# Moving the stores of the B matrices to DRAM from the sync queue to the GpSimd queue

A Trainium2 kernel in raw Bass, reviewed for correctness before it was run.

## The reference

~~~python
import numpy as np
import jax
import jax.numpy as jnp
def _softmax(x, axis=-1):
    return jax.nn.softmax(x, axis=axis)
def _gelu(x):
    return jax.nn.gelu(x, approximate=True)
def _silu(x):
    return jax.nn.silu(x)
def _sigmoid(x):
    return jax.nn.sigmoid(x)
def _layernorm(x, axis=-1, eps=1e-05):
    m = jnp.mean(x, axis=axis, keepdims=True)
    v = jnp.var(x, axis=axis, keepdims=True)
    return (x - m) / jnp.sqrt(v + eps)
def _scatter_add(tgt, idx, src, axis=0):
    return tgt.at[idx].add(src)
def _segment_sum(src, seg, n):
    return jax.ops.segment_sum(src, seg, n)
kernel_name = 'mk_cond_resid_d2_seqx_r2_a2378c'
def setup_inputs(seed: int=0):
    np.random.seed(seed)
    _w = jnp.asarray
    def _rec_inputs():
        import jax
        import jax.numpy as jnp
        _rk = jax.random.key(seed)
        x = -7.109e-05 + 0.9999 * jax.random.normal(jax.random.fold_in(_rk, 1), (128, 128, 2048), jnp.float32)
        _lenS = 128 - jax.random.randint(jax.random.fold_in(_rk, 7), (128,), 0, max(1, 128 // 4) + 1, jnp.int32)
        _lenS2 = 128 - jax.random.randint(jax.random.fold_in(_rk, 8), (128,), 0, max(1, 128 // 4) + 1, jnp.int32)
        itok_B_0_15 = jax.random.randint(jax.random.fold_in(_rk, 11), (128,), 0, 16, jnp.int32)
        itok_B_8_3872 = jax.random.randint(jax.random.fold_in(_rk, 12), (128,), 8, 3873, jnp.int32)
        return (x, itok_B_0_15, itok_B_8_3872)
    x, itok_B_0_15, itok_B_8_3872 = _rec_inputs()
    def _L0_cond_setup():
        import jax, jax.numpy as jnp
        import numpy as np
        NUM_CONDITIONS = 16
        IN_CH = 128
        OUT_CH = 128
        B = 64
        T = 2048
        key = jax.random.key(seed)
        k_x, k_w, k_c = jax.random.split(key, 3)
        x = jax.random.normal(k_x, (B, IN_CH, T), dtype=jnp.float32)
        bound = float(np.sqrt(6.0 / IN_CH))
        weights = jax.random.uniform(k_w, (NUM_CONDITIONS, IN_CH, OUT_CH), dtype=jnp.float32, minval=-bound, maxval=bound)
        condition = jax.random.randint(k_c, (B,), 0, NUM_CONDITIONS, dtype=jnp.int64)
        return {'x': x, 'weights': weights, 'condition': condition}
    _L0_cond_all = _L0_cond_setup()
    _L0_cond_in = {k: v for k, v in _L0_cond_all.items() if k in ('weights',)}
    del _L0_cond_all
    def _L1_cond_setup():
        import math
        import jax, jax.numpy as jnp
        import numpy as np
        H, N, B, L = (128, 64, 16, 2048)
        DT_MIN, DT_MAX = (0.001, 0.1)
        def _get_kernel(log_dt, C, log_A_real, A_imag, length):
            Cc = C[..., 0] + 1j * C[..., 1]
            dt = jnp.exp(log_dt)
            A = -jnp.exp(log_A_real) + 1j * A_imag
            dtA = A * dt[:, None]
            P = dtA[:, :, None] * jnp.arange(length, dtype=jnp.float32)
            Cs = Cc * (jnp.exp(dtA) - 1.0) / A
            K = 2.0 * jnp.einsum('hn,hnl->hl', Cs, jnp.exp(P)).real
            return K
        key = jax.random.key(seed)
        ks = jax.random.split(key, 6)
        u = jax.random.normal(ks[0], (B, H, L), dtype=jnp.float32)
        length = jax.random.randint(ks[1], (B,), 0, L)
        log_dt = jax.random.uniform(ks[2], (H,), dtype=jnp.float32) * (math.log(DT_MAX) - math.log(DT_MIN)) + math.log(DT_MIN)
        C = jax.random.normal(ks[3], (H, N, 2), dtype=jnp.float32)
        log_A_real = jnp.log(0.5 * jnp.ones((H, N), dtype=jnp.float32))
        A_imag = math.pi * jnp.broadcast_to(jnp.arange(N, dtype=jnp.float32), (H, N))
        D = jax.random.normal(ks[4], (H,), dtype=jnp.float32)
        return {'u': u, 'length': length, 'log_dt': log_dt, 'C': C, 'log_A_real': log_A_real, 'A_imag': A_imag, 'D': D}
    _L1_cond_all = _L1_cond_setup()
    _L1_cond_in = {k: v for k, v in _L1_cond_all.items() if k in ('log_dt', 'C', 'log_A_real', 'A_imag', 'D')}
    del _L1_cond_all
    return {'x': x, 'itok_B_0_15': itok_B_0_15, 'itok_B_8_3872': itok_B_8_3872, 'L0_cond_weights': _L0_cond_in['weights'], 'L1_cond_log_dt': _L1_cond_in['log_dt'], 'L1_cond_C': _L1_cond_in['C'], 'L1_cond_log_A_real': _L1_cond_in['log_A_real'], 'L1_cond_A_imag': _L1_cond_in['A_imag'], 'L1_cond_D': _L1_cond_in['D']}
def reference(x, itok_B_0_15, itok_B_8_3872, L0_cond_weights, L1_cond_log_dt, L1_cond_C, L1_cond_log_A_real, L1_cond_A_imag, L1_cond_D):
    import jax
    import jax.numpy as jnp
    def _L0_cond_ref(x, weights, condition):
        import jax, jax.numpy as jnp
        import numpy as np
        NUM_CONDITIONS = 16
        IN_CH = 128
        OUT_CH = 128
        B = 64
        T = 2048
        W = weights[condition]
        return jnp.einsum('bct,bcd->bdt', x, W)
    def _L1_cond_ref(u, length, log_dt, C, log_A_real, A_imag, D):
        import math
        import jax, jax.numpy as jnp
        import numpy as np
        H, N, B, L = (128, 64, 16, 2048)
        DT_MIN, DT_MAX = (0.001, 0.1)
        def _get_kernel(log_dt, C, log_A_real, A_imag, length):
            Cc = C[..., 0] + 1j * C[..., 1]
            dt = jnp.exp(log_dt)
            A = -jnp.exp(log_A_real) + 1j * A_imag
            dtA = A * dt[:, None]
            P = dtA[:, :, None] * jnp.arange(length, dtype=jnp.float32)
            Cs = Cc * (jnp.exp(dtA) - 1.0) / A
            K = 2.0 * jnp.einsum('hn,hnl->hl', Cs, jnp.exp(P)).real
            return K
        Bq, Hq, Lq = u.shape
        mask = (jnp.arange(Lq) < length[:, None]).astype(u.dtype)
        u_m = u * mask[:, None, :]
        kernel = _get_kernel(log_dt, C, log_A_real, A_imag, Lq)
        n = 2 * Lq
        k_f = jnp.fft.rfft(kernel, n=n)
        u_f = jnp.fft.rfft(u_m, n=n)
        y = jnp.fft.irfft(u_f * k_f, n=n)[..., :Lq]
        y = y + u_m * D[:, None]
        return y * mask[:, None, :]
    x = x + _L0_cond_ref(x, L0_cond_weights, itok_B_0_15)
    x = x + _L1_cond_ref(x, itok_B_8_3872, L1_cond_log_dt, L1_cond_C, L1_cond_log_A_real, L1_cond_A_imag, L1_cond_D)
    return x
_drawn_inputs = setup_inputs
def setup_inputs(seed=0):
    import zlib
    import numpy as np
    out = dict(_drawn_inputs(seed))
    spreads = {'L1_cond_log_A_real': (-0.6931471824645996, 0.2)}
    factors = {}
    for name, (base, spread) in spreads.items():
        noise = np.random.default_rng([zlib.crc32(name.encode()), seed]).standard_normal(out[name].shape)
        drawn = base * np.exp(spread * noise) if base else spread * noise
        out[name] = jnp.asarray(drawn.astype(out[name].dtype))
    for name, factor in factors.items():
        out[name] = (out[name] * factor).astype(out[name].dtype)
    return out
~~~

## The kernel before

This version passed the check below.

Parts that the change does not touch are left out, as marked.

~~~python
import concourse.bass as bass
from concourse import mybir
from contextlib import ExitStack
B, H, T = 128, 128, 2048
P = 128
N = 64
NCOND = 16
CHUNK = 256
NSEG = 2
SEG = T // NSEG
NCH = SEG // CHUNK
NBLK = SEG // P
BANK = 512
NQ = SEG // BANK
SLOTS = 4
GROUPS = H // SLOTS
AHEAD = 4
ROWS_FIRST = B + AHEAD
SETUP = 2, 4, 19, 20, 28, 29
ROW_GROUPS = (B - AHEAD) // SLOTS
PAD = 1024
PIECE = 256
COPIES = 16
KROW = P + CHUNK
ROUND = 12582912.0
LOG2E = 1.4426950408889634
LN2 = (0.693359375, -2.12194440e-4)
TWO_PI = (6.28125, 1.9350051879882812e-3, 3.019915981956752e-7)
INV_2PI = 0.15915494309189535
SIN_SCALE = 6.283185
EXP_POLY = [1 / 5040, 1 / 720, 1 / 120, 1 / 24, 1 / 6, 0.5, 1.0, 1.0]
HIGH, LOW = 17, 16
NEXP = HIGH + LOW
NTRIG = 2 * NEXP
COL_P1, COL_P2, COL_Q1, COL_Q2 = 0, HIGH, 2 * HIGH, 2 * HIGH + LOW
COL_M, COL_R, COL_DP = NTRIG, NTRIG + 2, NTRIG + 4
NCOL = NTRIG + 5
HS = 16
C_EYE, C_SWAP, C_ONES, C_TAU, C_OFF, C_EXP, C_DELTA = 0, 128, 256, 384, 384 + NTRIG, 384 + 2 * NTRIG, 384 + 2 * NTRIG + NEXP
NCONST = C_DELTA + CHUNK
def s4d_program(nc, x, cond, length, weights, log_dt, c_in, log_a_real, a_imag, d_in, const_in, out):
    fp32, fp32r, int32, uint8 = mybir.dt.float32, mybir.dt.float32r, mybir.dt.int32, mybir.dt.uint8
    ALU = mybir.AluOpType
    ACT = mybir.ActivationFunctionType
    x1_dram = [nc.dram_tensor(f"x1_scratch{i}", (B, H * SEG + PAD), fp32, kind="Internal").ap() for i in range(NSEG)]
    k_dram = nc.dram_tensor("k_scratch", (H, COPIES, 3 * KROW), fp32, kind="Internal").ap()
    b_dram = nc.dram_tensor("b_scratch", (H, P, 4 * P), fp32, kind="Internal").ap()
    edge_dram = nc.dram_tensor("edge_scratch", (H, P, B), fp32, kind="Internal").ap()
    ctx = ExitStack()
    with ctx:
        def sb(name, shape, dt=fp32):
            return ctx.enter_context(nc.sbuf_tensor(name, shape, dt))
        def sem(name):
            return ctx.enter_context(nc.semaphore(name))
        views = ExitStack()
        tile_r = [views.enter_context(nc.sbuf_tensor(f"tile_r{i}", [P, SEG], fp32r)) for i in range(SLOTS)]
# ... lines 57 to 87 left out
        ck = [sb(f"ck{i}", [P, 2], fp32r) for i in range(SLOTS)]
        b_mat = [sb(f"b_mat{i}", [P, 2, 2, P], fp32r) for i in range(SLOTS)]
        b_hi, b_lo = [b[:, 0, :, :] for b in b_mat], [b[:, 1, :, :] for b in b_mat]
        k_rows = [sb(f"k_rows{i}", [COPIES, 3, KROW]) for i in range(2)]
        toep = [sb(f"toep{i}", [P, P]) for i in range(SLOTS)]
# ... lines 93 to 99 left out
        def early(name, shape):
            return set_up.enter_context(nc.sbuf_tensor(name, shape, fp32))
# ... lines 102 to 121 left out
        bank = [ctx.enter_context(nc.psum_tensor(f"bank{i}", [P, BANK], fp32)) for i in range(8)]
# ... lines 123 to 144 left out
        turned_done = sem("turned_done")
        turned_kept = sem("turned_kept")
        sin_arg = sem("sin_arg")
        sin_done = sem("sin_done")
        decay_done = sem("decay_done")
        x1_loaded = [sem(f"x1_loaded{i}") for i in range(SLOTS)]
        x2_stored = [sem(f"x2_stored{i}") for i in range(SLOTS)]
        par_ready = sem("par_ready")
        e_ready = sem("e_ready")
        mats_ready = sem("mats_ready")
        gen_made = sem("gen_made")
        b_half = sem("b_half")
        b_stored = [sem(f"b_stored{i}") for i in range(SLOTS)]
        b_loaded = [sem(f"b_loaded{i}") for i in range(SLOTS)]
        b_ready = sem("b_ready")
        e_half = sem("e_half")
        e_split = sem("e_split")
        k_made = sem("k_made")
        k_half = sem("k_half")
        k_ready = sem("k_ready")
        ck_split = sem("ck_split")
        halves_made = sem("halves_made")
        k_stored = [sem(f"k_stored{i}") for i in range(2)]
        toep_loaded = [sem(f"toep_loaded{i}") for i in range(SLOTS)]
        edge_saved = [sem(f"edge_saved{i}") for i in range(2)]
        edge_loaded = [sem(f"edge_loaded{i}") for i in range(2)]
        u_made = sem("u_made")
        u_half = sem("u_half")
        u_ready = sem("u_ready")
        s_made = sem("s_made")
        s_ready = sem("s_ready")
        s_half = sem("s_half")
        s_split = sem("s_split")
        y_made = sem("y_made")
        y_seen = sem("y_seen")
        y_taken = sem("y_taken")
        def exp_steps(eng, link, dst, work, work_i):
            v, k, r, p = work
            link(eng.tensor_scalar(v, v, -87.0, 88.0, ALU.max, ALU.min))
            link(eng.tensor_scalar(k, v, LOG2E, ROUND, ALU.mult, ALU.add))
            link(eng.tensor_scalar(k, k, -ROUND, None, ALU.add))
            link(eng.tensor_scalar(r, k, -LN2[0], None, ALU.mult))
            link(eng.tensor_tensor(r, r, v, ALU.add))
            link(eng.tensor_scalar(v, k, -LN2[1], None, ALU.mult))
            link(eng.tensor_tensor(r, r, v, ALU.add))
            link(eng.tensor_scalar(work_i, k, 127.0, float(2 ** 23), ALU.add, ALU.mult))
            link(eng.tensor_scalar(p, r, EXP_POLY[0], EXP_POLY[1], ALU.mult, ALU.add))
            for c in EXP_POLY[2:]:
                link(eng.tensor_tensor(p, p, r, ALU.mult))
                link(eng.tensor_scalar(p, p, c, None, ALU.add))
            link(eng.tensor_tensor(dst, p, work_i.bitcast(fp32), ALU.mult))
        def row_groups(eng, group, *setup):
            group(0)
            for first, last, share in zip((1,) + SETUP, SETUP + (GROUPS,), setup + (None,)):
                with eng.Fori(first, last) as g:
                    group(g)
                if share:
                    share()
            for g in range(GROUPS, ROWS_FIRST // SLOTS):
                group(g)
        def channel_groups(eng, group):
            group(0, 0, True)
            with eng.Fori(1, ROW_GROUPS - 1) as g:
                group(g, 0, True)
            group(ROW_GROUPS - 1, 0, True)
            for g in range(ROW_GROUPS, GROUPS):
                group(g, 0, False)
            with eng.Fori(GROUPS, NSEG * GROUPS - 1) as g:
                group(g, 1, False)
            group(NSEG * GROUPS - 1, 1, False)
        def later(g, j, seg, d):
            k, gd = g * SLOTS + (j + d), g + (j + d) // SLOTS
            if isinstance(g, int):
                if k >= NSEG * H:
                    return None
                seg = k // H
            return seg, k, gd
        def states_before(seg, k):
            return k * NCH if seg == 0 else k * (NCH - 1) + H
        def splits_before(seg, k):
            return k * (NCH - 1) if seg == 0 else k * NCH - H
        def mats_before(seg, k):
            return k * 2 if seg == 0 else k + H
        def e_before(seg, k):
            return k * 3
        block = ctx.enter_context(nc.Block())
        NSETUP = 7
        @block.sync
        def _(sp):
            sp.dma_start(const[:, :], const_in).then_inc(w_in, 16)
            sp.dma_start(w_all[:, :, :], weights.rearrange("k c d -> c k d")).then_inc(w_in, 16)
            for dst, src in ((cond_sb[:, 0:B], cond.rearrange("(a b) -> a b", a=1)),
                             (cond_sb[:, B:2 * B], cond.rearrange("(a b) -> a b", a=1)),
                             (logs[:, 0:N], log_a_real), (logs[:, N:N + 1], log_dt.rearrange("(h a) -> h a", a=1)),
                             (aim[:, :], a_imag), (c_sb[:, :, :], c_in),
                             (len_i[:, :], length.rearrange("(b a) -> b a", a=1))):
                sp.dma_start(dst, src).then_inc(consts_in, 16)
            sp.dma_start(d_bc[:, :], d_in.rearrange("(a h) -> a h", a=1).to_broadcast([P, H])).then_inc(consts_in, 16)
            def load_row(n, j, seg, b):
                if not (isinstance(n, int) and n < SLOTS):
                    sp.wait_ge(row_made, n * NQ - (SLOTS - 1) * NQ)
                sp.dma_start(row_x[j][:, :], x[bass.ds(b, 1), :, seg * SEG:(seg + 1) * SEG].rearrange("a c t -> (a c) t")).then_inc(x_loaded[j], 16)
            def rows(g, seg):
                for j in range(SLOTS):
                    n = g * SLOTS + j
                    load_row(n, j, seg, n if seg == 0 else n - B)
            def load_x1(seg, k, j, gd):
                if isinstance(k, int) and k % H == 0:
                    for i in range(SLOTS):
                        sp.wait_ge(x1_stored[i], 16 * (B // SLOTS) * (seg + 1))
                if not (isinstance(k, int) and k < SLOTS):
                    sp.wait_ge(x2_stored[j], gd * 16 * NQ if seg == 0 else gd * 16 + 16 * GROUPS)
                sp.dma_start(tile[j], x1_dram[seg][:, bass.ds(k * SEG - seg * H * SEG, SEG)]).then_inc(x1_loaded[j], 16)
            def store_kernel(k, j):
                i = j % 2
                sp.wait_ge(k_ready, k + 1)
                sp.dma_start(k_dram[bass.ds(k, 1), :, :].rearrange("a s w -> (a s) w"), k_rows[i][:, :, :].rearrange("s n w -> s (n w)")).then_inc(k_stored[i], 16)
            def load_toeplitz(seg, k, j, gd):
                if seg == 0:
                    sp.wait_ge(k_stored[j % 2], gd * 32 + (j // 2 + 1) * 16)
                else:
                    sp.wait_ge(y_made, k * NQ - 3 * NQ)
                row = k_dram[bass.ds(k - seg * H, 1), 0:1, 0:1]
                for n, dst, first in ((1, t_hi[j][:, :].bitcast(fp32), 0), (2, t_lo[j][:, :].bitcast(fp32), 0), (0, toep[j][:, :], P)):
                    skewed = bass.AP(row.tensor, row.offset + (n * KROW + first), [[3 * KROW + P // COPIES, COPIES], [1, P // COPIES], [1, CHUNK - first]])
                    sp.dma_start(dst, skewed).then_inc(toep_loaded[j], 16)
            def store_x2_half(k, j, q):
                sp.wait_ge(y_taken, k * NQ + (q + 1))
                sp.dma_start(out[:, bass.ds(k, 1), q * BANK:(q + 1) * BANK].rearrange("b a t -> b (a t)"), tile[j][:, q * BANK:(q + 1) * BANK]).then_inc(x2_stored[j], 16)
            def load_edge(k, j):
                i = j % 2
                if isinstance(k, int) and k < H + 2:
                    sp.wait_ge(edge_saved[i], 16 * (H // 2))
                else:
                    sp.wait_ge(s_split, k * NCH - (2 * NCH + H - 1))
                    sp.wait_ge(s_made, k * (NCH - 1) + (H + 1 - 2 * (NCH - 1)))
                sp.dma_start(edge[i][:, :], edge_dram[bass.ds(k - H, 1), :, :].rearrange("a n b -> (a n) b")).then_inc(edge_loaded[i], 16)
            def store_b(k, j):
                sp.wait_ge(b_ready, k + 1)
                sp.dma_start(b_dram[bass.ds(k, 1), :, :].rearrange("a s n -> (a s) n"), b_mat[j][:, :, :, :].bitcast(fp32).rearrange("s h a n -> s (h a n)")).then_inc(b_stored[j], 16)
            def load_b(k, j):
                if isinstance(k, int) and k < H + SLOTS:
                    sp.wait_ge(b_stored[j], 16 * GROUPS)
                sp.wait_ge(y_made, k * NQ - 3 * NQ)
                sp.dma_start(b_mat[j][:, :, :, :].bitcast(fp32).rearrange("s h a n -> s (h a n)"), b_dram[bass.ds(k - H, 1), :, :].rearrange("a s n -> (a s) n")).then_inc(b_loaded[j], 16)
            rows(0, 0)
            with sp.Fori(1, SETUP[-1] + 1) as g:
                rows(g, 0)
            sp.wait_ge(pads_zeroed, 2)
            for k in range(2):
                store_kernel(k, k)
                store_b(k, k)
            with sp.Fori(SETUP[-1] + 1, GROUPS) as g:
                rows(g, 0)
            for g in range(GROUPS, ROWS_FIRST // SLOTS):
                rows(g, 1)
            load_toeplitz(0, 0, 0, 0)
            sp.wait_ge(par_ready, 1)
            load_x1(0, 0, 0, 0)
            store_kernel(2, 2)
            store_b(2, 2)
            load_x1(0, 1, 1, 0)
            for n in range(ROWS_FIRST, ROWS_FIRST + 3):
                load_row(n, n % SLOTS, 1, n - B)
            def interleaved(g, with_rows):
                for j in range(SLOTS):
                    k = g * SLOTS + j
                    after, then, third = (later(g, j, 0, d) for d in (1, 2, 3))
                    j1, j2, j3 = ((j + d) % SLOTS for d in (1, 2, 3))
                    load_x1(then[0], k + 2, j2, then[2])
                    if after[0] == 0:
                        load_toeplitz(0, k + 1, j1, after[2])
                    if then[0] == 1:
                        load_toeplitz(1, k + 2, j2, then[2])
                    if not (isinstance(k, int) and k == 0):
                        store_x2_half(k - 1, j3, 1)
                    if with_rows and not (isinstance(g, int) and k + 3 >= B - AHEAD):
                        load_row(k + ROWS_FIRST + 3, j3, 1, k + AHEAD + 3)
                    if then[0] == 0 and not (isinstance(k, int) and k == 0):
                        store_b(k + 2, j2)
                    if third[0] == 1:
                        load_b(k + 3, j3)
                    store_x2_half(k, j, 0)
                    sp.wait_ge(s_ready, states_before(0, k) + NCH)
                    sp.dma_start(edge_dram[bass.ds(k, 1), :, :].rearrange("a n b -> (a n) b"), edge[j % 2][:, :]).then_inc(edge_saved[j % 2], 16)
                    if then[0] == 1:
                        load_edge(k + 2, j2)
                    if third[0] == 0:
                        store_kernel(k + 3, j3)
                if isinstance(g, int) and g == GROUPS - 1:
                    store_x2_half(k, j, 1)
                    load_x1(1, k + 3, j3, third[2])
            def last_segment(g):
                for j in range(SLOTS):
                    k = g * SLOTS + j
                    then, third = later(g, j, 1, 2), later(g, j, 1, 3)
                    j2, j3 = (j + 2) % SLOTS, (j + 3) % SLOTS
                    if then:
                        load_toeplitz(1, k + 2, j2, then[2])
                        load_edge(k + 2, j2)
                    if third:
                        load_b(k + 3, j3)
                        load_x1(1, k + 3, j3, third[2])
            channel_groups(sp, lambda g, seg, with_rows: last_segment(g) if seg else interleaved(g, with_rows))
            for j in range(SLOTS):
                sp.wait_ge(x2_stored[j], 16 * (NQ + 1) * GROUPS)
        @block.gpsimd
        def _(pool):
            done = [0]
            def link(ins):
                done[0] += 1
                ins.then_inc(pool_step, 1)
                pool.wait_ge(pool_step, done[0])
            for i in range(2):
                pool.memset(k_rows[i][:, :, CHUNK:KROW], 0.0).then_inc(pads_zeroed, 1)
            pool.iota(step_i, [[1, T]], base=0, channel_multiplier=0).then_inc(steps_made, 1)
            pool.wait_ge(turned_kept, 2)
            pool.wait_ge(consts_in, 16 * (NSETUP + 1))
            pool.wait_ge(w_in, 32)
            def bc(ap, k):
                return ap.unsqueeze(2).to_broadcast([P, HS, k])
            for q in range(H // HS):
                hs = slice(q * HS, (q + 1) * HS)
                w, r = tg[0][:, :, :], tg[1][:, :, :]
                link(pool.tensor_tensor(w, bc(f_t[:, hs], NTRIG), tau.unsqueeze(1).to_broadcast([P, HS, NTRIG]), ALU.mult))
                for last in (False, True):
                    link(pool.tensor_scalar(r, w, ROUND, -ROUND, ALU.add, ALU.add))
                    if last:
                        link(pool.tensor_tensor(table[:, hs, 0:NTRIG], w, r, ALU.subtract))
                    else:
                        link(pool.tensor_tensor(w, w, r, ALU.subtract))
                        link(pool.tensor_tensor(w, w, off.unsqueeze(1).to_broadcast([P, HS, NTRIG]), ALU.add))
                pool.sem_inc(sin_arg, 1)
            pool.wait_ge(sin_done, 2)
            pool.wait_ge(decay_done, 1)
            for q in range(H // HS):
                hs = slice(q * HS, (q + 1) * HS)
                for col, k0, k in ((COL_P1, 0, HIGH), (COL_P2, 0, HIGH), (COL_Q1, HIGH, LOW), (COL_Q2, HIGH, LOW)):
                    link(pool.tensor_tensor(table[:, hs, col:col + k], table[:, hs, col:col + k], decay[:, hs, k0:k0 + k], ALU.mult))
            link(pool.tensor_copy(table[:, :, COL_R], table[:, :, COL_P1 + HIGH - 1]))
            link(pool.tensor_scalar(table[:, :, COL_R + 1], table[:, :, COL_P2 + HIGH - 1], -1.0, None, ALU.mult))
            link(pool.tensor_scalar(table[:, :, COL_DP], d_bc[:, :], 1.0, None, ALU.add))
            pool.wait_ge(ck_split, 1)
            def make_e(seg, k, j):
                if not (isinstance(k, int) and k < SLOTS):
                    pool.wait_ge(gen_made, k - 3 if seg == 0 else H)
                    pool.wait_ge(k_made, k - 3 if seg == 0 else H)
                    pool.wait_ge(e_split, k - 3)
                    pool.wait_ge(e_ready, e_before(seg, k))
                if seg == 0:
                    pool.tensor_copy(ck[j][:, :], ck_all[:, bass.ds(k, 1), :].rearrange("p a n -> p (a n)"))
                pool.tensor_copy(par[j][:, :], table[:, bass.ds(k - seg * H, 1), :].rearrange("p a k -> p (a k)")).then_inc(par_ready, 1)
                pool.wait_ge(par_ready, k + 1)
                for n, (p0, q0) in enumerate(((COL_P1, COL_Q1), (COL_P2, COL_Q2))):
                    pool.tensor_tensor(outer[:, n, :].rearrange("p (a b) -> p a b", b=LOW),
                                       par[j][:, p0:p0 + LOW].unsqueeze(2).to_broadcast([P, LOW, LOW]),
                                       par[j][:, q0:q0 + LOW].unsqueeze(1).to_broadcast([P, LOW, LOW]),
                                       ALU.mult).then_inc(e_ready, 1)
                pool.wait_ge(e_ready, e_before(seg, k) + 2)
                pool.tensor_tensor(e_mat[j][:, :], outer[:, 0, CHUNK - 1::-1], outer[:, 1, CHUNK - 1::-1], ALU.add).then_inc(e_ready, 1)
            for k in range(SLOTS):
                if k:
                    pool.wait_ge(e_ready, e_before(0, k))
                make_e(0, k, k)
            pool.wait_ge(w_halved, 1)
            def split_row(m, j):
                i, n = j % 2, m + ROWS_FIRST
                which = pool.value_load(cond_sb[0:1, bass.ds(n, 1)], min_val=0, max_val=NCOND - 1)
                pool.wait_ge(row_made, n * NQ - NQ)
                whole, half = (a[:, bass.ds(which, 1), :].rearrange("c k d -> c (k d)") for a in (w_all, w_all_hi))
                pool.tensor_copy(w_hi[i][:, :], half)
                pool.tensor_tensor(w_lo[i][:, :], whole, half.bitcast(fp32), ALU.subtract)
                pool.wait_ge(row_halved, m + 1)
                for at in range(0, SEG, PIECE):
                    cols = slice(at, at + PIECE)
                    last = pool.tensor_tensor(x_lo[i][:, cols], row_x[j][:, cols], x_hi[i][:, cols].bitcast(fp32), ALU.subtract)
                last.then_inc(row_split, 1)
            split_row(0, 0)
            def channels(g, with_rows):
                for j in range(SLOTS):
                    make_e(0, g * SLOTS + j, j)
                    if with_rows or j < 3:
                        split_row(g * SLOTS + (j - 3), (j + 1) % SLOTS)
            with pool.Fori(1, ROW_GROUPS) as g:
                channels(g, True)
            for g in range(ROW_GROUPS, GROUPS):
                channels(g, False)
            with pool.Fori(GROUPS, NSEG * GROUPS) as g:
                for j in range(SLOTS):
                    make_e(1, g * SLOTS + j, j)
        @block.scalar
        def _(act):
            def base_sines():
                act.wait_ge(base_arg, 1)
                nc.scalar.activation(trig_out[:, :, :], trig_arg[:, :, :], ACT.Sin, scale=SIN_SCALE).then_inc(base_trig, 1)
            def pick_w(n, j):
                if isinstance(n, int) and n == 0:
                    act.wait_ge(w_ready, 1)
                if not (isinstance(n, int) and n < SLOTS):
                    act.wait_ge(row_made, n * NQ - (SLOTS - 1) * NQ)
                which = act.value_load(cond_sb[0:1, bass.ds(n, 1)], min_val=0, max_val=NCOND - 1)
                nc.scalar.activation(w_sel[j][:, :], w_all[:, bass.ds(which, 1), :].rearrange("c k d -> c (k d)"), ACT.Copy).then_inc(w_picked, 1)
            def halve_x(m, j, q):
                i, n, cols = j % 2, m + ROWS_FIRST, slice(q * BANK, (q + 1) * BANK)
                if q == 0:
                    act.wait_ge(row_made, n * NQ - NQ)
                    act.wait_ge(x_loaded[j], n * 4 + (16 - j * 4))
                ins = nc.scalar.activation(x_hi[i][:, cols], row_x[j][:, cols], ACT.Copy)
                if q == NQ - 1:
                    ins.then_inc(row_halved, 1)
            def take_row(n, j, q, from_bank):
                if q == 0 and not (isinstance(n, int) and n < SLOTS):
                    act.wait_ge(x1_stored[j], n * 4 - j * 4)
                act.wait_ge(row_made, n * NQ + (q + 1))
                nc.scalar.activation(row_y[j][:, q * BANK:(q + 1) * BANK], from_bank[:, :], ACT.Copy).then_inc(row_taken, 1)
            def store_row(n, j, seg, b):
                act.wait_ge(row_taken, n * NQ + NQ)
                act.dma_start(x1_dram[seg][bass.ds(b, 1), 0:H * SEG].rearrange("a (h t) -> (a h) t", t=SEG), row_y[j][:, :]).then_inc(x1_stored[j], 16)
            def rows(g):
                for j in range(SLOTS):
                    n = g * SLOTS + j
                    for q in range(NQ):
                        take_row(n, j, q, bank[(j % 2) * NQ + q])
                        if q == 0:
                            pick_w(n + 2, (j + 2) % SLOTS)
                    if isinstance(g, int) and g >= GROUPS:
                        store_row(n, j, 1, n - B)
                    else:
                        store_row(n, j, 0, n)
            def keep_parameters():
                act.wait_ge(turned_done, 5)
                for n, dst in enumerate((ar_t[:, :], f_t[:, :], table[:, :, COL_M], table[:, :, COL_M + 1])):
                    last = nc.scalar.activation(dst, bank[4][:, n * P:(n + 1) * P], ACT.Copy)
                last.then_inc(turned_kept, 1)
                nc.scalar.activation(ck_all[:, :, 0], bank[5][:, 0:P], ACT.Copy).then_inc(turned_kept, 1)
            def make_sines(half):
                act.wait_ge(sin_arg, H // HS)
                part = table[:, half * (H // 2):(half + 1) * (H // 2), 0:NTRIG]
                nc.scalar.activation(part, part, ACT.Sin, scale=SIN_SCALE).then_inc(sin_done, 1)
            def keep_b(k, j):
                act.wait_ge(gen_made, k + 1)
                act.wait_ge(k_made, k + 1)
                if not (isinstance(k, int) and k < SLOTS):
                    act.wait_ge(b_stored[j], k * 4 - j * 4)
                nc.scalar.activation(b_hi[j], b_part, ACT.Copy).then_inc(b_half, 1)
            def halve_e(seg, k, j):
                act.wait_ge(e_ready, e_before(seg, k) + 3)
                if not (isinstance(k, int) and k < SLOTS):
                    act.wait_ge(y_made, k * NQ - 3 * NQ)
                nc.scalar.activation(e_hi[j][:, :], e_mat[j][:, :], ACT.Copy).then_inc(e_half, 1)
            def first_matrices(k):
                for e in ((0, 1), (2,))[k]:
                    halve_e(0, e, e)
                keep_b(k, k)
            act.wait_ge(consts_in, 16 * (NSETUP + 1))
            act.wait_ge(w_in, 32)
            nc.scalar.activation(eye_r[:, :], eye, ACT.Copy).then_inc(eye_made, 1)
            pick_w(0, 0)
            pick_w(1, 1)
            row_groups(act, rows, base_sines, keep_parameters, lambda: make_sines(0), lambda: make_sines(1), lambda: first_matrices(0), lambda: first_matrices(1))
            def keep_u(k, j, q):
                act.wait_ge(u_made, k * NQ + (q + 1))
                blocks = t_bank[q][:, :].rearrange("s (k b) -> s k b", b=B)
                nc.scalar.activation(u_odd[j % 2][:, 2 * q:2 * q + 2, :], blocks[:, 1::2, :], ACT.Copy)
                nc.scalar.activation(u_hi[j % 2][:, 4 * q:4 * q + 4, :], blocks, ACT.Copy).then_inc(u_half, 1)
            def keep_s(seg, k, j, c):
                made = states_before(seg, k) + c
                act.wait_ge(s_made, made)
                if c == NCH and not (isinstance(k, int) and k < 2):
                    act.wait_ge(edge_saved[j % 2], k * 8 - j % 2 * 8)
                dst = edge[j % 2] if c == NCH else state[c]
                nc.scalar.activation(dst[:, :], s_bank[j % 2][:, (c - 1) * P:c * P], ACT.Copy).then_inc(s_ready, 1)
                if c < NCH:
                    act.wait_ge(s_ready, made)
                    nc.scalar.activation(s_hi[c][:, :], state[c][:, :], ACT.Copy).then_inc(s_half, 1)
            def store_x2(k, j):
                act.wait_ge(y_taken, k * NQ + NQ)
                act.dma_start(out[:, bass.ds(k - H, 1), SEG:2 * SEG].rearrange("b a t -> b (a t)"), tile[j]).then_inc(x2_stored[j], 16)
            def halve_edge(k, j, gd):
                act.wait_ge(edge_loaded[j % 2], gd * 32 + (j // 2 + 1) * 16 - 16 * H // 2)
                act.wait_ge(y_made, k * NQ)
                nc.scalar.activation(s_hi[0][:, :], edge[j % 2][:, :], ACT.Copy).then_inc(s_half, 1)
            keep_b(2, 2)
            for q in range(NQ):
                keep_u(0, 0, q)
            nc.scalar.activation(w_all_hi[:, :, :], w_all[:, :, :], ACT.Copy).then_inc(w_halved, 1)
            for q in range(NQ):
                halve_x(0, 0, q)
            def channels(g, seg, with_rows):
                for j in range(SLOTS):
                    k = g * SLOTS + j
                    j1, j3 = (j + 1) % SLOTS, (j + 3) % SLOTS
                    after, third = later(g, j, seg, 1), later(g, j, seg, 3)
                    next_row = with_rows and not (isinstance(g, int) and k + 1 >= B - AHEAD)
                    if seg == 1:
                        halve_edge(k, j, g)
                    if third and seg == 0:
                        halve_e(third[0], k + 3, j3)
                    if next_row:
                        for q in range(NQ):
                            halve_x(k + 1, j1, q)
                    keep_s(seg, k, j, 1)
                    if after:
                        keep_u(k + 1, j1, 0)
                    keep_s(seg, k, j, 2)
                    if after:
                        keep_u(k + 1, j1, 1)
                    keep_s(seg, k, j, 3)
                    if with_rows:
                        take_row(k + ROWS_FIRST, j, 0, row_bank)
                    if not (isinstance(k, int) and k == 0) and (with_rows or (seg == 0 and k == B - AHEAD)):
                        store_row(k + (ROWS_FIRST - 1), (j + 3) % SLOTS, 1, k + (AHEAD - 1))
                    if third and third[0] == 0:
                        keep_b(k + 3, j3)
                    if seg == 0:
                        keep_s(seg, k, j, NCH)
                    if with_rows:
                        take_row(k + ROWS_FIRST, j, 1, row_bank)
                    if seg == 1:
                        if third:
                            halve_e(1, k + 3, j3)
                        store_x2(k, j)
            channel_groups(act, channels)
        @block.vector
        def _(dve):
# ... lines 570 to 640 left out
            def mats(seg, k, j):
                i, p = j % 2, par[j]
                dve.wait_ge(par_ready, k + 1)
                if seg == 0 and not (isinstance(k, int) and k < 2):
                    dve.wait_ge(gen_made, k - 1)
                if not (isinstance(k, int) and k < 4):
                    dve.wait_ge(y_made, k * NQ - 3 * NQ)
                def pairs(dst, col):
# ... lines 649 to 653 left out
            def keep_k(k, j):
                i = j % 2
                dve.wait_ge(gen_made, k + 1)
                if not (isinstance(k, int) and k < 2):
                    dve.wait_ge(k_stored[i], k * 8 - i * 8)
                v.scalar_tensor_tensor(k_rows[i][:, 0, 0:CHUNK], delta[0:COPIES, CHUNK - 1::-1], par[j][0:COPIES, COL_DP:COL_DP + 1],
# ... lines 660 to 668 left out
            def split_b(k, j):
                dve.wait_ge(b_half, k + 1)
                v.tensor_tensor(b_lo[j], b_part, b_hi[j].bitcast(fp32), ALU.subtract).then_inc(b_ready, 1)
            def split_e(k, j):
                dve.wait_ge(e_half, k + 1)
# ... lines 674 to 733 left out
        def _(pe):
# ... lines 735 to 740 left out
            def row_product(n, j, q, to_bank):
                if q == 0:
                    pe.wait_ge(x_loaded[j], n * 4 + (16 - j * 4))
                    pe.wait_ge(w_picked, n + 1)
                if not (isinstance(n, int) and n < 2):
                    pe.wait_ge(row_taken, n * NQ + (q + 1 - 2 * NQ))
                mm(to_bank[:, :], w_sel[j][:, :], row_x[j][:, q * BANK:(q + 1) * BANK], start=True, stop=True).then_inc(row_made, 1)
# ... lines 748 to 751 left out
            def turn(k, j, q):
                if not (isinstance(k, int) and k == 0):
                    pe.wait_ge(u_ready, k * NQ + (q - 1))
                for n in range(4):
# ... lines 756 to 758 left out
            def make_mats(k, j):
# ... lines 760 to 762 left out
                pe.wait_ge(e_split, k + 1)
                if not (isinstance(k, int) and k == 0):
                    pe.wait_ge(b_ready, k)
                split_mm(k_part, ck[j][:, 0:1].to_broadcast([P, P]), ck[j][:, 1:2].to_broadcast([P, P]), e_hi[j][:, :], e_lo[j][:, :], start=True, stop=True)
                for p in range(2):
# ... lines 768 to 779 left out
            def drive(seg, k, j):
                i, n = j % 2, NCH - seg
                if seg == 0:
                    pe.wait_ge(b_ready, k + 1)
                else:
                    pe.wait_ge(b_loaded[j], k * 4 + (16 - j * 4 - 4 * H))
                pe.wait_ge(u_ready, k * NQ + NQ)
                if not (isinstance(k, int) and k < 2):
                    pe.wait_ge(s_ready, states_before(seg, k - 1))
                u = [a[i][:, :, :].rearrange("s (c p) b -> s c p b", p=2)[:, 0:n, :, :] for a in (u_hi, u_lo)]
# ... lines 790 to 813 left out
            def channels(g, seg, with_rows):
                for j in range(SLOTS):
# ... lines 816 to 823 left out
                    for c in range(NCH):
                        if c >= 1 - seg and c < NCH - seg:
                            advance(seg, k, j, c)
                        if c % 2 == 0 and not (isinstance(k, int) and k == 0):
                            pe.wait_ge(y_taken, k * NQ + (c // 2 - 1))
                        from_chunk(k, j, c)
# ... lines 830 to 849 left out
_INS = ["x", "itok_B_0_15", "itok_B_8_3872", "L0_cond_weights", "L1_cond_log_dt", "L1_cond_C",
# ... lines 851 to 865 left out
def kernel(**inputs):
# ... lines 867 to 871 left out
    for name, a in [(n, np.ascontiguousarray(inputs[n])) for n in _INS] + [("constants", _constants(np))]:
        arrays[f"in_{name}"] = a
        args.append(nc.dram_tensor(f"in_{name}", a.shape, mybir.dt.from_np(a.dtype), kind="ExternalInput").ap())
    out = nc.dram_tensor("out_0", (B, H, T), mybir.dt.float32, kind="ExternalOutput").ap()
# ... lines 876 to 879 left out
~~~

## The change

The sync engine's instruction stream is crowded: row loads, x1 loads, Toeplitz loads, kernel stores, edge traffic and the stores of the split B matrices all wait there in order. The change takes the B stores out of that stream and issues them from GpSimd. Inside the `channels` loop each store sits two channels behind the E matrix that GpSimd is about to build, so the awaited matrix should normally be ready. The semaphores, the DRAM scratch and the later reload in the second segment stay as they were.

~~~diff
--- before.py
+++ after.py
@@ -278,11 +278,8 @@
                 else:
                     sp.wait_ge(s_split, k * NCH - (2 * NCH + H - 1))
                     sp.wait_ge(s_made, k * (NCH - 1) + (H + 1 - 2 * (NCH - 1)))
                 sp.dma_start(edge[i][:, :], edge_dram[bass.ds(k - H, 1), :, :].rearrange("a n b -> (a n) b")).then_inc(edge_loaded[i], 16)
-            def store_b(k, j):
-                sp.wait_ge(b_ready, k + 1)
-                sp.dma_start(b_dram[bass.ds(k, 1), :, :].rearrange("a s n -> (a s) n"), b_mat[j][:, :, :, :].bitcast(fp32).rearrange("s h a n -> s (h a n)")).then_inc(b_stored[j], 16)
             def load_b(k, j):
                 if isinstance(k, int) and k < H + SLOTS:
                     sp.wait_ge(b_stored[j], 16 * GROUPS)
                 sp.wait_ge(y_made, k * NQ - 3 * NQ)
@@ -292,18 +289,16 @@
                 rows(g, 0)
             sp.wait_ge(pads_zeroed, 2)
             for k in range(2):
                 store_kernel(k, k)
-                store_b(k, k)
             with sp.Fori(SETUP[-1] + 1, GROUPS) as g:
                 rows(g, 0)
             for g in range(GROUPS, ROWS_FIRST // SLOTS):
                 rows(g, 1)
             load_toeplitz(0, 0, 0, 0)
             sp.wait_ge(par_ready, 1)
             load_x1(0, 0, 0, 0)
             store_kernel(2, 2)
-            store_b(2, 2)
             load_x1(0, 1, 1, 0)
             for n in range(ROWS_FIRST, ROWS_FIRST + 3):
                 load_row(n, n % SLOTS, 1, n - B)
             def interleaved(g, with_rows):
@@ -319,10 +314,8 @@
                     if not (isinstance(k, int) and k == 0):
                         store_x2_half(k - 1, j3, 1)
                     if with_rows and not (isinstance(g, int) and k + 3 >= B - AHEAD):
                         load_row(k + ROWS_FIRST + 3, j3, 1, k + AHEAD + 3)
-                    if then[0] == 0 and not (isinstance(k, int) and k == 0):
-                        store_b(k + 2, j2)
                     if third[0] == 1:
                         load_b(k + 3, j3)
                     store_x2_half(k, j, 0)
                     sp.wait_ge(s_ready, states_before(0, k) + NCH)
@@ -406,8 +399,11 @@
                 if k:
                     pool.wait_ge(e_ready, e_before(0, k))
                 make_e(0, k, k)
             pool.wait_ge(w_halved, 1)
+            def store_b(k, j):
+                pool.wait_ge(b_ready, k + 1)
+                pool.dma_start(b_dram[bass.ds(k, 1), :, :].rearrange("a s n -> (a s) n"), b_mat[j][:, :, :, :].bitcast(fp32).rearrange("s h a n -> s (h a n)")).then_inc(b_stored[j], 16)
             def split_row(m, j):
                 i, n = j % 2, m + ROWS_FIRST
                 which = pool.value_load(cond_sb[0:1, bass.ds(n, 1)], min_val=0, max_val=NCOND - 1)
                 pool.wait_ge(row_made, n * NQ - NQ)
@@ -419,17 +415,22 @@
                     cols = slice(at, at + PIECE)
                     last = pool.tensor_tensor(x_lo[i][:, cols], row_x[j][:, cols], x_hi[i][:, cols].bitcast(fp32), ALU.subtract)
                 last.then_inc(row_split, 1)
             split_row(0, 0)
+            for k in range(2):
+                store_b(k, k)
             def channels(g, with_rows):
                 for j in range(SLOTS):
+                    store_b(g * SLOTS + (j - 2), (j + 2) % SLOTS)
                     make_e(0, g * SLOTS + j, j)
                     if with_rows or j < 3:
                         split_row(g * SLOTS + (j - 3), (j + 1) % SLOTS)
             with pool.Fori(1, ROW_GROUPS) as g:
                 channels(g, True)
             for g in range(ROW_GROUPS, GROUPS):
                 channels(g, False)
+            for k in range(H - 2, H):
+                store_b(k, k % SLOTS)
             with pool.Fori(GROUPS, NSEG * GROUPS) as g:
                 for j in range(SLOTS):
                     make_e(1, g * SLOTS + j, j)
         @block.scalar
~~~

## The check

The check is the build for the chip, then a run in the instruction-level simulator with its race detector on. The run must end, and the outputs must be finite and agree with the reference within bounds. The ways it can end:

A. it passes
B. a data race: two accesses to the same memory (SBUF, PSUM or DRAM) that nothing orders, a PSUM bank conflict among them
C. a semaphore race: a wait that different increments can meet, or an increment or clear that is not ordered with a wait and can change what the wait sees
D. deadlock or hang: instructions wait on each other for ever, whether the build finds the cycle, the simulator stops, or the run times out
E. NaN or inf turns up in an output or on the way
F. wrong values: finite, but they differ from the reference by more than the check allows
G. a read of memory that was never written or still holds another tile's data, or an access out of bounds
H. the build refuses the kernel: no space, an operand or instruction that the hardware rules do not allow, or a check of the builder such as low-precision accumulation
I. the chip stops the program with an error

## The review, before the run

**Coverage of the stores.** Before `channels`, GpSimd stores k = 0 and 1. Inside it the call is `store_b(g * SLOTS + (j - 2), (j + 2) % SLOTS)`. At g = 1 this gives k = 2, 3, 4, 5 in slots 2, 3, 0, 1, and at g = 31 it ends at k = 125. `range(H - 2, H)` adds 126 and 127. All 128 channels are stored once, each with slot k mod 4. The smallest index in the loop is 2, so `bass.ds(k, 1)` stays in bounds.

**`b_stored` counts.** Each slot receives 32 × 16 = 512.
- `keep_b` waits for `k * 4 - j * 4`, which is 16 per earlier store of the slot. At k = 4 it needs 16, supplied by store 0.
- Store k+4 needs `b_ready`, which follows `keep_b(k+4)`, which waited for store k. Only one store per slot is in flight, so no partial sums mix.
- No sync DMA increments this semaphore any more.

**`b_mat` hazards.** ACT writes the high half and DVE the low half. `pool.wait_ge(b_ready, k + 1)` follows both through `b_half`. Overwriting waits on `b_stored`. In segment 1, `load_b` waits for `16 * GROUPS` on its own slot before it reads `b_dram` or overwrites `b_mat`. That also orders it after the earlier ACT and DVE writes, through the GpSimd DMA.

**Waits that sync lost.** Other sync transfers could have leaned on the removed `b_ready` waits.
- Toeplitz loads of segment 0 rely on `k_stored` and on the earlier `y_taken` waits in `store_x2_half`; those of segment 1 wait for `y_made`.
- Row loads rely on `row_made`, and x1 loads on `x2_stored`.
- The first x1 loads may reuse set-up memory. They still follow `par_ready`, and tile 1 also follows `k_ready` of 3.

**Deadlock, steady state.** GpSimd trip k runs `store_b(k-2)`, `make_e(k)`, `split_row(k-3)`.
- Store k-2 needs `keep_b(k-2)`, which ACT runs in channel k-5 after `take_row` of row m = k-5. That row's split came in GpSimd trip k-2, and E of k-2 is also built.
- In the other direction, `keep_b(k)` in ACT channel k-3 needs store k-4, issued in trip k-2. ACT's preceding `take_row` already needs `split_row(k-3)` from trip k, so GpSimd is past it.
- First trips: store 2 needs `keep_b(2)`, which ACT runs before its channel loop. The old sync order also required `b_ready` of 3 before it loaded row `ROWS_FIRST`, so DVE makes it early. Store 3 (trip 5) needs channel 0, whose E 3 and row split 0 are done.

**Deadlock, segment boundary.** This place deserves the least trust. Stores 126 and 127 now precede `make_e(1, 128)`, so the E of channel 128 waits for `split_b(127)`. The old code already waited there for `gen_made` and `k_made` of 128, which is slightly earlier.
- A cycle needs DVE to run `mats(1, 128)`, which waits for `par_ready` 129, before `split_b(127)`.
- `mats` waits for `y_made` of 250 at k = 128, so channel 124 is complete. With the three-channel lookahead used on ACT, it falls in DVE channel 125, while `keep_b(127)` is in ACT channel 124. The DVE order is not shown, but this fits.
- On ACT, `halve_e(1, 128)` comes in channel 125, after `keep_b(127)`.
- Sync waits for store 124 at its k = 125 `load_b(128)`. GpSimd issues it in trip 126, which needs nothing from later sync work.

**Hardware rules.** Both sides of the DMA are fp32 after `bitcast`, with 128 partitions of 2 KiB, so there is no cast and few descriptors. The Trainium skill's DMA page says software descriptor generation posts all 16 increments, so the waits stay valid. Its SBUF page reserves 16 KiB per partition for the descriptor ring. This appears to be the first GpSimd DMA in the kernel; a reserve shrunk far enough in the unseen builder call could make the build refuse it, but nothing shown suggests one.

**Numerics.** The data and the arithmetic are unchanged.

Chances: A 81%, B 3%, C 1%, D 8%, E 0.5%, F 1%, G 1%, H 4%, I 0.5%.

Forecast: A

## The result

The version failed with a data race.

~~~text
RaceCondition: Single-core race (core 0)
WRITE(b_mat3) without proper synchronization with prior op READ(b_mat3) that updates b_stored3 to 512, but this WRITE only waited on b_stored3 >= 496. Both are SDMA packets (numbered per (queue, engine) ring, over the whole run, in the order their producers registered them): prior is packets on SWDGE queue 0 (qPoolDynamic) engines 0,1,2,3,4,5,6,7,8,9,10,11,12,13,14,15 (#127 on engine 0); current is packets on HWDGE queue of SP (qSPDynamicHW) engines 0,1,2,3,4,5,6,7,8,9,10,11,12,13,14,15 (#1308 on engine 0): different DMA queues, and nothing but a waited semaphore orders packets across queues.  [cut]
Prior Instruction I-1680 :  PL DMACopy wait:S[b_ready]>=128 out=[dt.float32@b_scratch_set+8323072:[[512, 128], [1, 512]]] in=[dt.float32@b_mat3_set:[[512, 128], [1, 512]]] queue=qPoolDynamic mode=Copy oob_is_err=True cce_op=AluOpType.bypass single_packet=False ant_dge_precooked=False  update:S[b_stored3]+=16
Current Instruction I-801 :  SP DMACopy out=[dt.float32@b_mat3_set:[[512, 128], [1, 512]], R64[SP_bcreg0_lo:SP_bcreg0_hi]] in=[dt.float32@b_scratch_set:R[SP_tmp_799][[512, 128], [1, 512]], R64[SP_bcreg0_lo:SP_bcreg0_hi]] queue=qSPDynamicHW mode=Copy oob_is_err=True cce_op=AluOpType.bypass single_packet=False ant_dge_precooked=True  update:S[b_loaded3]+=16
~~~

## The repair

A later version passed the same check. Against the failing version:

~~~diff
--- before.py
+++ after.py
@@ -321,18 +321,19 @@
                     sp.wait_ge(s_ready, states_before(0, k) + NCH)
                     sp.dma_start(edge_dram[bass.ds(k, 1), :, :].rearrange("a n b -> (a n) b"), edge[j % 2][:, :]).then_inc(edge_saved[j % 2], 16)
                     if then[0] == 1:
                         load_edge(k + 2, j2)
                     if third[0] == 0:
                         store_kernel(k + 3, j3)
                 if isinstance(g, int) and g == GROUPS - 1:
                     store_x2_half(k, j, 1)
                     load_x1(1, k + 3, j3, third[2])
+                    sp.wait_ge(b_stored[j], 16 * GROUPS)
             def last_segment(g):
                 for j in range(SLOTS):
                     k = g * SLOTS + j
                     then, third = later(g, j, 1, 2), later(g, j, 1, 3)
                     j2, j3 = (j + 2) % SLOTS, (j + 3) % SLOTS
                     if then:
                         load_toeplitz(1, k + 2, j2, then[2])
                         load_edge(k + 2, j2)
                     if third:
~~~

## Why

The fault is a missing wait on slot 3. `store_b(127, 3)` reads `b_mat3` from the GpSimd queue. `load_b(131, 3)` writes `b_mat3` from the sync queue, and nothing makes it wait for that store.

The prior instruction is store 127. It waits for `b_ready` >= 128, and its output offset is 8323072 = 127 × 128 × 512, row 127 of `b_dram`. It raises `b_stored3` to 32 × 16 = 512.

The current instruction updates `b_loaded3`, so it is a `load_b` of slot 3. Its source address is held in a register, which fits a call inside a `Fori`. The guard in `load_b` is:

`if isinstance(k, int) and k < H + SLOTS:`

The bound 132 was meant to cover the first reload of all four slots, 128 to 131. Three of these are reached with Python integers. In `interleaved`, at g = 31, `third[0] == 1` holds for k = 125, 126 and 127. Those trips call `load_b(128, 0)`, `load_b(129, 1)` and `load_b(130, 2)`, and each waits for 512.

Channel 131 is loaded by `last_segment`, at g = 32, j = 0. That group runs inside `with eng.Fori(GROUPS, NSEG * GROUPS - 1) as g:`, so `k + 3` is not an `int` and the guard drops the wait. No shown sync line then waits for `b_stored[3]`.

What remains in `load_b` is `sp.wait_ge(y_made, k * NQ - 3 * NQ)`, 131 × 2 − 6 = 256, which is the end of channel 127. That channel's `drive` waited for `b_ready` 128, the same value that releases the store. The store and the load therefore both come after one event, with no edge from the store's completion to the load.

The 496 matches `keep_b(127, 3)` on ACT, which waits for `k * 4 - j * 4` = 508 − 12. That wait apparently reaches sync through `b_half`, `b_ready` and `y_made`. It covers store 123, not store 127. Some PE and DVE lines of this route are left out, so the route is inferred.

Before the change the guard was the same, yet the check passed. Store 127 was then a sync DMA, issued at k = 125 ahead of load 131 on the same queue. The message names the difference: "different DMA queues, and nothing but a waited semaphore orders packets across queues". That the old version leaned on this queue order is an inference from the code and the message.

The repair is one added line, `sp.wait_ge(b_stored[j], 16 * GROUPS)`, under `if isinstance(g, int) and g == GROUPS - 1:`. That block stands after the `for j` loop, so `j` is still 3. Sync now waits for `b_stored[3]` >= 512, which is all 32 stores of the slot, before it enters the second segment's loop and issues load 131. This creates the missing order and is a cure. Slots 0 to 2 already had their wait. No other line is changed, and the stores stay on GpSimd. The repaired version passed.

The evidence does not settle whether any wrong value would have appeared. The run stopped at the race report.

## On a chip

A run on a chip could be harmed too: if the GpSimd store were late, load 131 would put channel 3's matrix into `b_mat3` first, row 127 of `b_dram` would receive some of it, and channel 127 would give wrong finite values in the second segment. The DMA page of the Trainium skill says that the ordering a kernel author has between dependent DMAs is the completion semaphore. By the shown ACT order, store 127 is probably released well before `y_made` reaches 256, so the window may seldom be hit; no chip run is shown.

## The review in hindsight

The step that went wrong is: "In segment 1, `load_b` waits for `16 * GROUPS` on its own slot before it reads `b_dram` or overwrites `b_mat`." It claimed the wait for every slot, and it shows no check of `isinstance(k, int)` in the guard at each call.

The review walked one of these calls, `load_b(128)` at k = 125, where the integer guard holds. Listing all four first reloads would have shown that 131 falls to `last_segment` at g = 32. There `channel_groups` passes a `Fori` register, so the wait is not emitted. Every line needed for this was shown.

The section on waits that sync lost asked which other transfers leaned on the removed `b_ready` waits. It did not ask which sync DMAs leaned on sharing a queue with the removed stores. The reload into the same `b_mat` slot was the first candidate. The least-trusted place was put on a deadlock at the segment boundary, close in the code but the wrong kind of fault, and B got 3%.

## What to carry to other kernels

When a DMA moves to another issuing queue, list every DMA left on the old queue that touches the same buffer, and find a waited semaphore for each pair. Any order they had from sharing a queue is gone, and for a DMA that reads what an earlier DMA wrote a shared queue is no substitute for a waited completion semaphore. Where a wait is emitted only under `isinstance(k, int)`, evaluate the guard for every slot at its real call site, because a bound that covers the slot by number still emits nothing when the index is a loop register. A wait for an earlier store of the slot, here 496, does not cover the last one, at 512.
